# Slot timetable of the in-between jobs on the shared PSUM work bank in the cross-attention main loop

A Trainium2 kernel in raw Bass, reviewed for correctness before it was run.

## The reference

~~~python
import numpy as np
import jax
import jax.numpy as jnp
def _softmax(x, axis=-1):
    return jax.nn.softmax(x, axis=axis)
def _gelu(x):
    return jax.nn.gelu(x, approximate=True)
def _silu(x):
    return jax.nn.silu(x)
def _sigmoid(x):
    return jax.nn.sigmoid(x)
def _layernorm(x, axis=-1, eps=1e-05):
    m = jnp.mean(x, axis=axis, keepdims=True)
    v = jnp.var(x, axis=axis, keepdims=True)
    return (x - m) / jnp.sqrt(v + eps)
def _scatter_add(tgt, idx, src, axis=0):
    return tgt.at[idx].add(src)
def _segment_sum(src, seg, n):
    return jax.ops.segment_sum(src, seg, n)
kernel_name = 'mk_decoder_postln_d1_seqx_r4_60ae14'
def setup_inputs(seed: int=0):
    np.random.seed(seed)
    _w = jnp.asarray
    def _rec_inputs():
        import jax
        import jax.numpy as jnp
        _rk = jax.random.key(seed)
        x = -0.0005207 + 1.001 * jax.random.normal(jax.random.fold_in(_rk, 1), (8, 512, 256), jnp.float32)
        _lenS = 512 - jax.random.randint(jax.random.fold_in(_rk, 7), (8,), 0, max(1, 512 // 4) + 1, jnp.int32)
        _lenS2 = 1601 - jax.random.randint(jax.random.fold_in(_rk, 8), (8,), 0, max(1, 1601 // 4) + 1, jnp.int32)
        _ctx_1024P = jax.random.normal(jax.random.fold_in(_rk, 11), (8, 16, 256), jnp.float32)
        _ctx_1024c = jax.random.dirichlet(jax.random.fold_in(_rk, 511), 0.3 * jnp.ones((16,), jnp.float32), (8, 1601))
        _ctx_1024t = jnp.einsum('bsk,bkd->bsd', _ctx_1024c, _ctx_1024P)
        _ctx_1024t = _ctx_1024t * jax.lax.rsqrt(jnp.mean(jnp.square(_ctx_1024t)) + 1e-12) * 0.953939
        ctx_1024 = 2.81802e-05 + 1.00001 * (_ctx_1024t + 0.3 * jax.random.normal(jax.random.fold_in(_rk, 611), (8, 1601, 256), jnp.float32))
        _validS = jnp.arange(512)[None, :] < _lenS[:, None]
        _validS2 = jnp.arange(1601)[None, :] < _lenS2[:, None]
        _causal = jnp.tril(jnp.ones((512, 512), dtype=bool))
        mask_Bx1x1xS2_bf1 = jnp.ones((8, 1, 1, 1601), dtype=bool)
        return (x, ctx_1024, mask_Bx1x1xS2_bf1)
    x, ctx_1024, mask_Bx1x1xS2_bf1 = _rec_inputs()
    def _L0_attn_setup():
        import jax, jax.numpy as jnp
        import numpy as np
        DIMS, HEAD = (256, 16)
        HD = DIMS // HEAD
        MAX_ITER = 3
        B, T = (4, 512)
        def _ln(x, w, eps=1e-05):
            m = jnp.mean(x, axis=-1, keepdims=True)
            v = jnp.var(x, axis=-1, keepdims=True)
            return (x - m) * jax.lax.rsqrt(v + eps) * w
        key = jax.random.key(seed)
        ks = jax.random.split(key, 10)
        n = lambda k, s: jax.random.normal(k, s, jnp.float32) * 0.02
        z = lambda s: jnp.zeros(s, jnp.float32)
        o = lambda s: jnp.ones(s, jnp.float32)
        return {'x': jax.random.normal(ks[0], (B, T, DIMS), jnp.float32), 'Wq': n(ks[1], (DIMS, DIMS)), 'bq': z((DIMS,)), 'Wk': n(ks[2], (DIMS, DIMS)), 'Wv': n(ks[3], (DIMS, DIMS)), 'bv': z((DIMS,)), 'Wo': n(ks[4], (DIMS, DIMS)), 'bo': z((DIMS,)), 'lna_w': o((DIMS,)), 'lnc_w': o((HD,)), 'lnd_w': o((HD,)), 'Wlq': n(ks[5], (HD, HD)), 'blq': z((HD,)), 'Wlk': n(ks[6], (HD, HD)), 'blk': z((HD,)), 'Wlv': n(ks[7], (HD, HD)), 'blv': z((HD,)), 'temp': jnp.float32(1.0), 'threshold': jnp.float32(0.01), 'factor': jnp.float32(0.1)}
    _L0_attn_all = _L0_attn_setup()
    _L0_attn_in = {k: v for k, v in _L0_attn_all.items() if k in ('Wq', 'bq', 'Wk', 'Wv', 'bv', 'Wo', 'bo', 'lna_w', 'lnc_w', 'lnd_w', 'Wlq', 'blq', 'Wlk', 'blk', 'Wlv', 'blv', 'temp', 'threshold', 'factor')}
    del _L0_attn_all
    def _L0_xattn_setup():
        import jax, jax.numpy as jnp
        import numpy as np
        D_MODEL = 256
        N_HEADS = 16
        D_HEAD = D_MODEL // N_HEADS
        def _split_heads(x):
            B, L, D = x.shape
            return x.reshape(B, L, N_HEADS, D_HEAD).transpose(0, 2, 1, 3)
        key = jax.random.key(seed)
        ks = jax.random.split(key, 6)
        B, LQ, LK = (4, 128, 1024)
        scale = 1.0 / np.sqrt(D_MODEL)
        return {'q_in': jax.random.normal(ks[0], (B, LQ, D_MODEL), dtype=jnp.float32), 'mem': jax.random.normal(ks[1], (B, LK, D_MODEL), dtype=jnp.float32), 'mem_mask': jnp.ones((B, 1, 1, LK), dtype=bool), 'Wq': jax.random.normal(ks[2], (D_MODEL, D_MODEL), dtype=jnp.float32) * scale, 'Wk': jax.random.normal(ks[3], (D_MODEL, D_MODEL), dtype=jnp.float32) * scale, 'Wv': jax.random.normal(ks[4], (D_MODEL, D_MODEL), dtype=jnp.float32) * scale, 'Wo': jax.random.normal(ks[5], (D_MODEL, D_MODEL), dtype=jnp.float32) * scale}
    _L0_xattn_all = _L0_xattn_setup()
    _L0_xattn_in = {k: v for k, v in _L0_xattn_all.items() if k in ('Wq', 'Wk', 'Wv', 'Wo')}
    del _L0_xattn_all
    def _L0_ffn_setup():
        import jax, jax.numpy as jnp
        import numpy as np
        B, T, D, H, R, N = (16, 256, 256, 64, 64, 8)
        key = jax.random.key(seed)
        ks = jax.random.split(key, 8)
        s = lambda k, shape, fan: jax.random.normal(k, shape, jnp.float32) / np.sqrt(fan)
        return {'x': jax.random.normal(ks[0], (B, T, D), jnp.float32), 'W_base': s(ks[1], (D, D), D), 'b_base': jnp.zeros((D,), jnp.float32), 'W_enc': s(ks[2], (N, D, H), D), 'b_enc': jnp.zeros((N, H), jnp.float32), 'W_dec': s(ks[3], (N, H, D), H), 'b_dec': jnp.zeros((N, D), jnp.float32), 'W_down': s(ks[4], (N, D, R), D), 'b_down': jnp.zeros((N, R), jnp.float32), 'W_up': s(ks[5], (N, R, D), R), 'b_up': jnp.zeros((N, D), jnp.float32), 'connected_idx': jnp.arange(N, dtype=jnp.int32)}
    _L0_ffn_all = _L0_ffn_setup()
    _L0_ffn_in = {k: v for k, v in _L0_ffn_all.items() if k in ('W_base', 'b_base', 'W_enc', 'b_enc', 'W_dec', 'b_dec', 'W_down', 'b_down', 'W_up', 'b_up', 'connected_idx')}
    del _L0_ffn_all
    return {'x': x, 'ctx_1024': ctx_1024, 'mask_Bx1x1xS2_bf1': mask_Bx1x1xS2_bf1, 'L0_attn_Wq': _L0_attn_in['Wq'], 'L0_attn_bq': _L0_attn_in['bq'], 'L0_attn_Wk': _L0_attn_in['Wk'], 'L0_attn_Wv': _L0_attn_in['Wv'], 'L0_attn_bv': _L0_attn_in['bv'], 'L0_attn_Wo': _L0_attn_in['Wo'], 'L0_attn_bo': _L0_attn_in['bo'], 'L0_attn_lna_w': _L0_attn_in['lna_w'], 'L0_attn_lnc_w': _L0_attn_in['lnc_w'], 'L0_attn_lnd_w': _L0_attn_in['lnd_w'], 'L0_attn_Wlq': _L0_attn_in['Wlq'], 'L0_attn_blq': _L0_attn_in['blq'], 'L0_attn_Wlk': _L0_attn_in['Wlk'], 'L0_attn_blk': _L0_attn_in['blk'], 'L0_attn_Wlv': _L0_attn_in['Wlv'], 'L0_attn_blv': _L0_attn_in['blv'], 'L0_attn_temp': _L0_attn_in['temp'], 'L0_attn_threshold': _L0_attn_in['threshold'], 'L0_attn_factor': _L0_attn_in['factor'], 'L0_xattn_Wq': _L0_xattn_in['Wq'], 'L0_xattn_Wk': _L0_xattn_in['Wk'], 'L0_xattn_Wv': _L0_xattn_in['Wv'], 'L0_xattn_Wo': _L0_xattn_in['Wo'], 'L0_ffn_W_base': _L0_ffn_in['W_base'], 'L0_ffn_b_base': _L0_ffn_in['b_base'], 'L0_ffn_W_enc': _L0_ffn_in['W_enc'], 'L0_ffn_b_enc': _L0_ffn_in['b_enc'], 'L0_ffn_W_dec': _L0_ffn_in['W_dec'], 'L0_ffn_b_dec': _L0_ffn_in['b_dec'], 'L0_ffn_W_down': _L0_ffn_in['W_down'], 'L0_ffn_b_down': _L0_ffn_in['b_down'], 'L0_ffn_W_up': _L0_ffn_in['W_up'], 'L0_ffn_b_up': _L0_ffn_in['b_up'], 'L0_ffn_connected_idx': _L0_ffn_in['connected_idx']}
def reference(x, ctx_1024, mask_Bx1x1xS2_bf1, L0_attn_Wq, L0_attn_bq, L0_attn_Wk, L0_attn_Wv, L0_attn_bv, L0_attn_Wo, L0_attn_bo, L0_attn_lna_w, L0_attn_lnc_w, L0_attn_lnd_w, L0_attn_Wlq, L0_attn_blq, L0_attn_Wlk, L0_attn_blk, L0_attn_Wlv, L0_attn_blv, L0_attn_temp, L0_attn_threshold, L0_attn_factor, L0_xattn_Wq, L0_xattn_Wk, L0_xattn_Wv, L0_xattn_Wo, L0_ffn_W_base, L0_ffn_b_base, L0_ffn_W_enc, L0_ffn_b_enc, L0_ffn_W_dec, L0_ffn_b_dec, L0_ffn_W_down, L0_ffn_b_down, L0_ffn_W_up, L0_ffn_b_up, L0_ffn_connected_idx):
    import jax
    import jax.numpy as jnp
    def _L0_attn_ref(x, Wq, bq, Wk, Wv, bv, Wo, bo, lna_w, lnc_w, lnd_w, Wlq, blq, Wlk, blk, Wlv, blv, temp, threshold, factor):
        import jax, jax.numpy as jnp
        import numpy as np
        DIMS, HEAD = (256, 16)
        HD = DIMS // HEAD
        MAX_ITER = 3
        B, T = (4, 512)
        def _ln(x, w, eps=1e-05):
            m = jnp.mean(x, axis=-1, keepdims=True)
            v = jnp.var(x, axis=-1, keepdims=True)
            return (x - m) * jax.lax.rsqrt(v + eps) * w
        Bn, Tn, D = x.shape
        H, hd = (HEAD, HD)
        temp0 = jax.lax.stop_gradient(temp)
        thr = jax.lax.stop_gradient(threshold)
        fac = jax.lax.stop_gradient(factor)
        scale = hd ** (-0.25)
        xn = _ln(x, lna_w)
        q = (xn @ Wq.T + bq) * scale
        k = xn @ Wk.T * scale
        v = xn @ Wv.T + bv
        shp = lambda t: t.reshape(Bn, Tn, H, hd).transpose(0, 2, 1, 3)
        q, k, v = (shp(q), shp(k), shp(v))
        E = H
        sm_scale = 1.0 / float(np.sqrt(hd))
        qcur, kcur, vcur = (q, k, v)
        prev = jnp.zeros_like(q)
        attn_out = jnp.zeros_like(q)
        done = jnp.asarray(False)
        for it in range(MAX_ITER):
            ql = qcur[:, :, :E] @ Wlq.T + blq
            kl = kcur[:, :, :E] @ Wlk.T + blk
            vl = vcur[:, :, :E] @ Wlv.T + blv
            t_it = temp0 + 0.005 * it
            tscale = jnp.where((t_it != 1.0) & (t_it > 0), jax.lax.rsqrt(t_it), 1.0)
            qs = _ln(ql, lnc_w) * tscale
            ks_ = _ln(kl, lnd_w)
            logits = jnp.einsum('bhqd,bhkd->bhqk', qs, ks_) * sm_scale
            ai = jnp.einsum('bhqk,bhkd->bhqd', jax.nn.softmax(logits, axis=-1), vl)
            iter_out = jnp.zeros_like(qcur).at[:, :, :E].set(ai)
            diff = jnp.mean(jnp.abs(iter_out - prev))
            attn_out = jnp.where(done, attn_out, iter_out)
            done = done | (diff < thr + fac * diff) & (it > 0)
            prev = iter_out
            qcur = qcur + iter_out
            kcur, vcur = (kl, vl)
        out = attn_out.transpose(0, 2, 1, 3).reshape(Bn, Tn, D)
        return out @ Wo.T + bo
    def _L0_xattn_ref(q_in, mem, mem_mask, Wq, Wk, Wv, Wo):
        import jax, jax.numpy as jnp
        import numpy as np
        D_MODEL = 256
        N_HEADS = 16
        D_HEAD = D_MODEL // N_HEADS
        def _split_heads(x):
            B, L, D = x.shape
            return x.reshape(B, L, N_HEADS, D_HEAD).transpose(0, 2, 1, 3)
        q = _split_heads(q_in @ Wq.T)
        k = _split_heads(mem @ Wk.T)
        v = _split_heads(mem @ Wv.T)
        scores = jnp.einsum('bhqd,bhkd->bhqk', q, k) / jnp.sqrt(jnp.float32(D_HEAD))
        scores = jnp.where(mem_mask, scores, -jnp.inf)
        attn = jax.nn.softmax(scores, axis=-1)
        out = jnp.einsum('bhqk,bhkd->bhqd', attn, v)
        B, H, LQ, Dh = out.shape
        out = out.transpose(0, 2, 1, 3).reshape(B, LQ, H * Dh)
        return out @ Wo.T
    def _L0_ffn_ref(x, W_base, b_base, W_enc, b_enc, W_dec, b_dec, W_down, b_down, W_up, b_up, connected_idx):
        import jax, jax.numpy as jnp
        import numpy as np
        B, T, D, H, R, N = (16, 256, 256, 64, 64, 8)
        base = jnp.einsum('btd,de->bte', x, W_base) + b_base
        h = jax.nn.relu(jnp.einsum('btd,ndh->nbth', x, W_enc) + b_enc[:, None, None, :])
        recon = jnp.einsum('nbth,nhd->nbtd', h, W_dec) + b_dec[:, None, None, :]
        losses = jnp.mean((recon - x[None]) ** 2, axis=(2, 3))
        top1 = jnp.argmin(losses, axis=0)
        adp = connected_idx[top1]
        Wd, bd = (W_down[adp], b_down[adp])
        Wu, bu = (W_up[adp], b_up[adp])
        mid = jax.nn.relu(jnp.einsum('btd,bdr->btr', x, Wd) + bd[:, None, :])
        adapter_out = jnp.einsum('btr,brd->btd', mid, Wu) + bu[:, None, :]
        return base + adapter_out
    x = _layernorm(x + _L0_attn_ref(x, L0_attn_Wq, L0_attn_bq, L0_attn_Wk, L0_attn_Wv, L0_attn_bv, L0_attn_Wo, L0_attn_bo, L0_attn_lna_w, L0_attn_lnc_w, L0_attn_lnd_w, L0_attn_Wlq, L0_attn_blq, L0_attn_Wlk, L0_attn_blk, L0_attn_Wlv, L0_attn_blv, L0_attn_temp, L0_attn_threshold, L0_attn_factor), axis=-1)
    x = _layernorm(x + _L0_xattn_ref(x, ctx_1024, mask_Bx1x1xS2_bf1, L0_xattn_Wq, L0_xattn_Wk, L0_xattn_Wv, L0_xattn_Wo), axis=-1)
    x = _layernorm(x + _L0_ffn_ref(x, L0_ffn_W_base, L0_ffn_b_base, L0_ffn_W_enc, L0_ffn_b_enc, L0_ffn_W_dec, L0_ffn_b_dec, L0_ffn_W_down, L0_ffn_b_down, L0_ffn_W_up, L0_ffn_b_up, L0_ffn_connected_idx), axis=-1)
    return x
_drawn_inputs = setup_inputs
def setup_inputs(seed=0):
    import zlib
    import numpy as np
    out = dict(_drawn_inputs(seed))
    spreads = {'L0_attn_bq': (0.0, 0.8),
     'L0_attn_bv': (0.0, 0.8),
     'L0_attn_bo': (0.0, 0.1),
     'L0_attn_lna_w': (1.0, 0.6),
     'L0_attn_lnc_w': (1.0, 0.6),
     'L0_attn_lnd_w': (1.0, 0.6),
     'L0_attn_blq': (0.0, 0.8),
     'L0_attn_blk': (0.0, 0.8),
     'L0_attn_blv': (0.0, 0.8),
     'L0_ffn_b_base': (0.0, 0.1),
     'L0_ffn_b_enc': (0.0, 0.1),
     'L0_ffn_b_dec': (0.0, 0.1),
     'L0_ffn_b_down': (0.0, 0.1),
     'L0_ffn_b_up': (0.0, 0.1)}
    factors = {'L0_attn_Wq': 8.0,
     'L0_attn_Wk': 8.0,
     'L0_attn_Wv': 8.0,
     'L0_attn_Wo': 8.0,
     'L0_attn_Wlq': 8.0,
     'L0_attn_Wlk': 8.0,
     'L0_attn_Wlv': 8.0}
    for name, (base, spread) in spreads.items():
        noise = np.random.default_rng([zlib.crc32(name.encode()), seed]).standard_normal(out[name].shape)
        drawn = base * np.exp(spread * noise) if base else spread * noise
        out[name] = jnp.asarray(drawn.astype(out[name].dtype))
    for name, factor in factors.items():
        out[name] = (out[name] * factor).astype(out[name].dtype)
    return out
~~~

## The kernel before

This version passed the check below.

Parts that the change does not touch are left out, as marked.

~~~python
from contextlib import ExitStack
import concourse.bass as bass
from concourse import mybir
F32 = mybir.dt.float32
BF16 = mybir.dt.bfloat16
U8 = mybir.dt.uint8
I32 = mybir.dt.int32
ALU = mybir.AluOpType
ACT = mybir.ActivationFunctionType
AX = mybir.AxisListType
P = 128
B, T, D = 8, 512, 256
H, HD = 16, 16
S2 = 1601
QT = T // P
CH = D // P
HC = P // HD
GH = 4
NG = HC // GH
ITERS = 3
TOK = B * HD
EPS = 1e-5
SRING, MRING = 2, 2
NEG = -1e30
PARTS = 3
QPART = (0, 0, 1, 0, 1, 2)
KPART = (0, 1, 0, 2, 1, 0)
TOP = 3
ROW_A = (0, 64)
ROW_B = (51, 0)
R_MASK = (48, 112)
R_MAX = (49, 48)
ROWS = (99, 113)
TOP_ROWS = (slice(0, 49), slice(64, 113))
# ... lines 35 to 56 left out
def sbuf(nc, stack, name, shape, dt=F32):
    return stack.enter_context(nc.sbuf_tensor(name, shape, dt))
def program(nc, g):
    with ExitStack() as whole:
        g.sem = lambda name: whole.enter_context(nc.semaphore(name))
        banks = whole.enter_context(nc.psum_tensor("banks", [P, 6, T], F32))
# ... lines 63 to 66 left out
        g.av = whole.enter_context(nc.psum_tensor("values", [P, T], F32))
        g.W = whole.enter_context(nc.psum_tensor("work", [P, T], F32))
# ... lines 69 to 71 left out
        g.attn_dram = nc.dram_tensor("attn_dram", (B, HD, D), F32, kind="Internal").ap()
        g.part_dram = nc.dram_tensor("parts_dram", (CH, PARTS, P, T), BF16, kind="Internal").ap()
        g.kpart_dram = nc.dram_tensor("key_parts_dram", (CH, PARTS, P, S2), BF16, kind="Internal").ap()
        g.flat_dram = nc.dram_tensor("flat_dram", (2, SP_), BF16, kind="Internal").ap()
        g.mask_dram = nc.dram_tensor("mask_dram", (B, SP_), BF16, kind="Internal").ap()
        g.x1_dram = nc.dram_tensor("x1_dram", (B, T, D), F32, kind="Internal").ap()
        g.max_dram = nc.dram_tensor("max_dram", (2 * GH * QT, P), BF16, kind="Internal").ap()
        cross_attention_and_ffn(nc, g)
XKT = -(-S2 // P)
ROW_VECTORS = D + 5 * HD + ITERS + 2
COLUMNS = HC + TOK + 2 * CH
SP_ = XKT * P
PIECES = ((0, 401), (401, 400), (801, 400), (1201, 400))
NP = len(PIECES)
HP = HC // 2
WHOLE, REST = divmod(S2, T)
MAX_A_PAIR = QT * WHOLE + 1
MXG = GH // 2 * MAX_A_PAIR
MAX_A_SLOT = MXG // XKT
KBUF = 4
LEAD = 4
NE, EH, ER = 8, 64, 64
NPAIR = NE * EH // P
GROUPS = CH * NG
SLOTS = GROUPS * XKT
CHOOSE_STEPS = 11
PAIR = 2 * HD
PAIRS = TOK // PAIR
QUAD = P // PAIR
QUADS = H // QUAD
BQ_CENTRED, BK_CENTRED, BK, BV, LN_W = range(5)
N_BIAS = LN_W + ITERS
def short_self_attention(nc, g, s, view, beside):
# ... lines 105 to 202 left out
    SC = float(HD) ** -0.25
# ... lines 204 to 527 left out
            dve.wait_ge(root_ready, n)
            v.tensor_copy(rkx[:, first:end, :, :].rearrange("p n h d -> p (n h) d"),
                          rk[:, first:end, :].rearrange("p n h -> p (n h)").unsqueeze(2).broadcast_to(
                              [TOK, (end - first) * H, HD])).then_inc(rkx_ready, 1)
        def key_normed(it):
            dve.wait_ge(rkT_made, it + 1)
            src = bank[5][:, (it % 2) * D:(it % 2 + 1) * D]
            v.scalar_tensor_tensor(ck[:, it, :, :], ck[:, it, :, :], bcol[:, LN_W + it:LN_W + it + 1],
                                   src.rearrange("p (c t) -> p c t", c=CH), ALU.mult, ALU.mult).then_inc(ks_in, 1)
        def values_by_head(it):
            dve.wait_ge(vb_made, it + 1)
            v.tensor_tensor(vbd[it].rearrange("p n k (h d) -> p (n k) h d", d=HD),
                            g.banks[:, 3:5, :].rearrange("p b (m h d) -> p (b m) h d", h=QUAD, d=HD),
                            own_head[:].unsqueeze(1).unsqueeze(3).broadcast_to([P, PAIRS * QUADS, QUAD, HD]),
                            ALU.mult).then_inc(vb_in, 1)
        keys_squared(0)
        dve.wait_ge(vk_made, 1)
        v.tensor_scalar(rk[:, 0, :], bank[5][:, 0:H], 1.0 / HD, EPS, ALU.mult, ALU.add).then_inc(var_ready, 1)
        queries_squared(0)
        query_vars(0)
        beside("dve", "x stats")
        keys_squared(1)
        key_roots_wide(0, 1, 3)
        keys_squared(2)
        key_normed(0)
        dve.wait_ge(ks_in, 1)
        dve.wait_ge(stored, 16)
        for c in range(CH):
            v.tensor_tensor(ksM[0][:, c, :, :], ck[:, 0, c, :].unsqueeze(1).broadcast_to([P, HC, TOK]),
                            head[:].unsqueeze(2).broadcast_to([P, HC, TOK]), ALU.mult).then_inc(ksM_in, 1)
            if c == 0:
                dve.wait_ge(vk_made, 3)
                v.tensor_scalar(rk[:, 1:ITERS, :].rearrange("p n h -> p (n h)"), bank[1][:, D + H:D + ITERS * H], 1.0 / HD,
                                EPS, ALU.mult, ALU.add).then_inc(var_ready, 1)
        beside("dve", 0)
        sc3 = bank[0].rearrange("p (h t) -> p h t", t=PAIR)
        pr3 = pr.rearrange("p (h t) -> p h t", t=PAIR)
        for it in range(ITERS):
            if it:
                queries_squared(it)
                query_vars(it)
                if it == 1:
                    key_normed(2)
                beside("dve queries", it)
            if it == 2:
                dve.wait_ge(dsum_made, 1)
                link(v.tensor_scalar(diff[:], bank[2][:, 0:1], 1.0 / (B * T * D), None, ALU.mult))
                link(v.tensor_scalar(lim[:], diff[:], tf[:, 1:2], tf[:, 0:1], ALU.mult, ALU.add))
                link(v.tensor_tensor(keep[:], diff[:], lim[:], ALU.is_lt))
                link(v.tensor_scalar(other[:], keep[:], -1.0, 1.0, ALU.mult, ALU.add))
                link(v.tensor_scalar(outs[:, 1, :], outs[:, 1, :], keep[:], None, ALU.mult))
            dve.wait_ge(sc_made, it + 1)
            link(v.tensor_reduce(mx[:], sc3, AX.X, ALU.max))
            link(v.tensor_tensor(pr3, sc3, mx[:].unsqueeze(2).broadcast_to([TOK, H, PAIR]), ALU.subtract))
            dve.wait_ge(root_ready, (4, 7, 8)[it])
            v.tensor_tensor(pr3, pr3, rq[:].unsqueeze(2).broadcast_to([TOK, H, PAIR]), ALU.mult).then_inc(exp_ready, 1)
            if it == 0:
                key_roots_wide(1, 2, 5)
            values_by_head(it)
            if it == 0:
                key_normed(1)
            beside("dve scores", it)
            dve.wait_ge(exp_in, it + 1)
            link(v.tensor_reduce(rsum[:], pr3, AX.X, ALU.add))
            link(v.reciprocal(rsum[:], rsum[:]))
            dve.wait_ge(o_made, it + 1)
            v.tensor_tensor(outs[:, it, :].rearrange("p (h d) -> p h d", d=HD),
                            bank[2][:, 0:D].rearrange("p (h d) -> p h d", d=HD),
                            rsum[:].unsqueeze(2).broadcast_to([TOK, H, HD]), ALU.mult).then_inc(o_in, 1)
            if it < ITERS - 1:
                dve.wait_ge(oT_made, it + 1)
                v.scalar_tensor_tensor(qT, bank[2][:, D:2 * D].rearrange("p (c t) -> p c t", c=CH), bcol[:, BV:BV + 1], qT,
                                       ALU.add, ALU.add).then_inc(st_in, 1)
                if it == 0:
                    key_roots_wide(2, 3, 6)
                if it == 1:
                    v.tensor_tensor(adiff[:], outs[:, 1, :], outs[:, 0, :], ALU.subtract).then_inc(diff_ready, 1)
        dve.wait_ge(o_in, ITERS)
        v.scalar_tensor_tensor(xn[:], outs[:, 2, :], other[:], outs[:, 1, :], ALU.mult,
                               ALU.add).then_inc(sel_ready, 1)
        dve.wait_ge(selT_made, 1)
        v.tensor_scalar(xnT[:], bank[0][:, 0:D].rearrange("p (c t) -> p c t", c=CH), bcol[:, BV:BV + 1], None, ALU.add
                        ).then_inc(selT_in, 1)
        dve.wait_ge(proj_made, 1)
        beside("dve", "x")
        v.tensor_copy(proj[:], bank[1][:, 0:D]).then_inc(proj_in, 2)
    return self_sp, self_pool, self_act, self_pe, self_dve
def cross_attention_and_ffn(nc, g):
    sem, W, ident, ident_b, scores, pairs, av = g.sem, g.W, g.ident, g.ident_b, g.scores, g.max_scores, g.av
    Wb = W[:].bitcast(BF16)
    with ExitStack() as s:
        def sb(name, shape, dt=F32):
            return sbuf(nc, s, name, shape, dt)
        xqT, xkT, xvT, xoT, wbase = (sb(n, [P, CH, D]) for n in ("xqT", "xkT", "xvT", "xoT", "wbase"))
        wenc = sb("wenc", [P, CH, NE, EH])
        wdecT = sb("wdecT", [P, CH, NE * EH])
        gram = sb("gram", [P, NPAIR, P])
        wdb = sb("wdec_bdec", [P, NPAIR])
        bo = sb("bo_rows", [P, D])
        benc = sb("benc_cols", [P, NPAIR])
        bdec = sb("bdec_cols", [P, NE, CH])
        bsq = sb("bdec_squares", [P, CH, NE])
        cidx = sb("cidx", [P, NE], I32)
        cidxf = sb("cidx_f", [P, NE])
        iota = sb("iota", [P, NE])
        iotam = sb("iota_minus", [P, NE])
        minus2 = sb("minus_two", [P, P])
        halves = sb("halves", [P, 2])
        wdown = sb("wdown", [P, CH, ER])
        bdown = sb("bdown_col", [ER, 1])
        wup = sb("wup", [ER + 2, D])
        midT = sb("midT", [ER + 2, T])
        ctx = [sb("ctxT_a", [P, CH, S2])]
        kst = sb("xk_stacks", [P, CH, HP, 2, SP_], BF16)
        qst = sb("xq_stacks", [P, CH, HP, 2, T], BF16)
        vals = sb("xv_rows", [P, CH, XKT, HC, HD + 1])
        probs = sb("xprobs", [P, 2, GH, T])
        oS = sb("xo_unnormed", [P, T])
        rz = sb("xrsum", [P, QT, GH])
        nmp = sb("xneg_max_pieces", [P, 2, GH // 2, 2, QT, WHOLE + 1])
        nm = sb("xneg_max", [P, GH * QT])
        comb = sb("xneg_max_parts", [P, 2, GH * QT], BF16)
        mrow = sb("xneg_max_rows", [2 * GH * QT, P], BF16)
        kpart = sb("xk_parts", [P, KBUF, PARTS, PIECES[0][1]], BF16)
        krest = sb("xk_rest", [P, KBUF, PIECES[0][1]])
        qpart = sb("xq_parts", [P, PARTS, T], BF16)
        qrest = sb("xq_rest", [P, T])
        xa = sb("xa", [P, QT, D])
        at = sb("attn_rows", [HD, D])
        xT = sb("xT", [P, CH, T])
        ox = sb("ox", [P, QT, D])
        x2 = sb("x2", [P, QT, D])
        x2T = sb("x2T", [P, CH, T])
        hT = sb("hT", [P, NPAIR, T])
        err = sb("err", [P, 2, T])
        loss = sb("loss", [P, NPAIR])
        lrows = sb("loss_rows", [P, 1 + CH, NE])
        xsum = sb("x2_sums", [P, CH])
        l8 = sb("l8", [P, NE])
        pick = sb("pick", [P, NE])
        sc = sb("sc", [P, 4])
        adp = sb("adp", [1, 1], I32)
        stats = sb("xstats", [P, 2, QT, 6])
        meanvar = sb("xmeanvar", [P, 2, QT, 2])
        rstd = sb("xrstd", [P, 2, QT])
        loaded = sem("x_weights_in")
        zeroed = sem("x_zeroed")
        made = sem("x_made")
        exped = sem("x_exped")
        summed = sem("x_summed")
        evac = sem("x_values_out")
        x1_in = sem("x_x1_in")
        lrows_ready = sem("x_loss_rows")
        adp_ready = sem("x_adapter")
        adp_in = sem("x_adapter_in")
        out_done = sem("x_out")
        own = {e: sem(f"x_own_{e}") for e in ("dve", "pool")}
        def signals(stage):
            x1 = {w: {"x1": sem(f"{stage}_{w}_x1")} for w in ("meanvar", "rstd", "normed")}
            return {
                "mxd": sem(f"{stage}_max_made"),
                "mxr": sem(f"{stage}_max_read"),
                "comb_ready": sem(f"{stage}_max_parts"),
                "mrow_out": sem(f"{stage}_max_rows_out"),
                "max_in": sem(f"{stage}_max_in"),
                "w_full": sem(f"{stage}_work_full"),
                "w_free": sem(f"{stage}_work_free"),
                "khigh": sem(f"{stage}_k_high"),
                "kmid": sem(f"{stage}_k_mid"),
                "klow": sem(f"{stage}_k_low"),
                "qhigh": sem(f"{stage}_q_high"),
                "qmid": sem(f"{stage}_q_mid"),
                "qlow": sem(f"{stage}_q_low"),
                "qparts_out": sem(f"{stage}_q_parts_out"),
                "stacked": sem(f"{stage}_stacked_top"),
                "stacked_low": sem(f"{stage}_stacked_low"),
                "c_in": sem(f"{stage}_ctx_in"),
                "x_in": sem(f"{stage}_x_in"),
                "sum_ready": sem(f"{stage}_summed_x"),
                "x1_out": sem(f"{stage}_x1_out"),
                "kparts_out": [sem(f"{stage}_k_parts_out{i}") for i in range(KBUF)],
                "mv_ready": x1["meanvar"], "rstd_ready": x1["rstd"], "normed": x1["normed"],
            }
        front, loop = signals("front"), signals("loop")
        loop["mv_ready"]["x2"], loop["rstd_ready"]["x2"] = sem("x_meanvar_x2"), sem("x_rstd_x2")
        loop["normed"]["x2"] = sem("x_normed_x2")
        on = dict(front)
        NOW, NEXT, PREV = 0, 1, -1
        IN_BETWEEN = {
            1: ("otr", 3, PREV), 2: ("oT", 0, PREV), 4: ("oT", 1, PREV), 8: ("x1T", 0, NEXT), 10: ("max", 1, NOW),
            11: ("x1T", 1, NEXT), 12: ("x2T", 0, PREV), 14: ("otr", 0, NOW), 16: ("x2T", 1, PREV), 18: ("v", 3, NOW),
            23: ("max", 2, NOW), 27: ("otr", 1, NOW), 35: ("loss", 0, PREV), 36: ("max", 3, NOW),
            41: ("otr", 2, NOW), 49: ("max", 0, NEXT),
        }
        SLOT_END = [
            (("kproj", 0, NEXT), 1), (("kproj", 1, NEXT), 1), (("v", 0, NOW), 2), (("xo", 0, PREV), 2),
            (("xo", 1, PREV), 2), (("v", 1, NOW), 2), (("kproj", 2, NEXT), 1), (("kproj", 3, NEXT), 1),
            (("qproj", 0, NEXT), 2), (("v", 2, NOW), 2), (("enc", 0, PREV), 2), (("gram", 0, PREV), 2),
            (("enc", 1, PREV), 2), (("kproj", 4, NEXT), 1), (("gram", 1, PREV), 2), (("enc", 2, PREV), 2),
            (("gram", 2, PREV), 3), (("enc", 3, PREV), 2), (("gram", 3, PREV), 2), (("kproj", 5, NEXT), 1),
            (("kproj", 6, NEXT), 1), (("kproj", 7, NEXT), 1), (("v", 4, NEXT), 2), (("v", 5, NEXT), 2),
            (("mid", 0, PREV), 2), (("y", 0, PREV), 2), (("y", 1, PREV), 2), (("v", 6, NEXT), 2),
            (("qproj", 1, NEXT), 2), (("v", 7, NEXT), 1),
        ]
        AT_END = [(job, part, parts) for job, parts in SLOT_END for part in range(parts)]
        assert len(AT_END) == SLOTS
        IN_FIRST_BATCH = {("xo", 0): ("wdT", 0, 0), ("xo", 1): ("wdT", 1, 0), ("enc", 0): ("gw", 0, 0),
                          ("gram", 0): ("gw", 1, 0), ("enc", 1): ("gw", 2, 0), ("gram", 1): ("gw", 3, 0)}
        FIRST_VALUES = (("v", 0, 0), ("v", 1, 0))
        def norm_steps(step, what, first, last, rel):
            return [(step, what, q, rel) for q in range(first, last)]
        def choose_steps(first, last):
            return [("choose", "adapter", n, PREV) for n in range(first, last)]
        VECTOR_WORK = {
            2: norm_steps("stats", "x1", 0, 2, NEXT), 3: norm_steps("stats", "x1", 2, 4, NEXT),
            4: [("aggr", "x1", 0, NEXT)], 5: norm_steps("apply", "x1", 0, 2, NEXT),
            6: norm_steps("apply", "x1", 2, 4, NEXT), 7: norm_steps("stats", "x2", 0, 2, PREV),
            8: norm_steps("stats", "x2", 2, 4, PREV), 9: [("aggr", "x2", 0, PREV)],
            10: norm_steps("apply", "x2", 0, 2, PREV), 11: norm_steps("apply", "x2", 2, 4, PREV),
            35: choose_steps(0, 4), 36: choose_steps(4, 8), 37: choose_steps(8, CHOOSE_STEPS),
            45: norm_steps("stats", "y", 0, 2, PREV), 47: norm_steps("stats", "y", 2, 4, PREV),
            48: [("aggr", "y", 0, PREV)], 49: norm_steps("apply", "y", 0, 2, PREV),
            50: norm_steps("apply", "y", 2, 4, PREV),
        }
        def there(b, rel):
            return 0 <= b + rel < B
        def job_of(entry, b):
            name, i, rel = entry
            if b == 0 and rel == PREV:
                return IN_FIRST_BATCH.get((name, i))
            if b == 0 and (name, i, b + rel) in FIRST_VALUES:
                return None
            return (name, i, b + rel) if there(b, rel) else None
        def in_between(sl):
            b, t = divmod(sl, SLOTS)
            return job_of(IN_BETWEEN[t], b) if t in IN_BETWEEN else None
        def at_end(sl):
            b, t = divmod(sl, SLOTS)
            entry, part, parts = AT_END[t]
            return job_of(entry, b), part, parts
        def ends_at(sl):
            job, part, parts = at_end(sl)
            return job if part == parts - 1 else None
        def vector_work_at(sl):
            b, t = divmod(sl, SLOTS)
            return [(step, what, q, b + rel) for step, what, q, rel in VECTOR_WORK.get(t, []) if there(b, rel)]
        def work_in_order():
            for sl in range(B * SLOTS):
                job, part, parts = at_end(sl)
                for one in (in_between(sl), job if part == 0 else None):
                    if one:
                        yield one
        PE_BESIDE = {"scores": {1: [(("kproj", 2, 0), 0, 1)], 2: [(("qproj rest", 0, 0), 0, 1)]},
                     "values": {0: [(("kproj", 1, 0), 0, 2)], 1: [(("kproj", 3, 0), 0, 2)]},
                     "turned": {0: [(("kproj", 1, 0), 1, 2)], 1: [(("kproj", 3, 0), 1, 2)]}}
        VECTOR_BESIDE = {"": {0: ("kproj", 0, 0)}, "queries": {1: ("kproj", 1, 0), 2: ("kproj", 3, 0)},
                         "scores": {1: ("kproj", 2, 0), 2: ("qproj rest", 0, 0)}}
        BESIDE = [("kproj", i, 0) for i in range(NP)] + [("qproj rest", 0, 0)]
        AFTER = [("x1T head", 0, 0), ("qproj head", 0, 0)]
        BETWEEN_TILES = {5: ("kproj", 4, 0), 8: ("kproj", 5, 0), 11: ("v", 4, 0), 14: ("kproj", 6, 0), 17: ("v", 5, 0),
                         20: ("kproj", 7, 0), 22: ("v", 6, 0), 24: ("qproj", 1, 0), MXG + 1: ("max", 0, 0),
                         MXG + 2: ("v", 7, 0), MXG + 4: ("v", 0, 0), MXG + 6: ("v", 1, 0)}
        FIRST = Phase(True, [*BESIDE, *AFTER, *BETWEEN_TILES.values()])
        last = B - 1
        MAIN = Phase(False, work_in_order())
        def uses_before(i, b):
            return 2 * (b - 1) + i
        def pe_begin(ph, job):
            taken = ph.order.before(job)
            if taken:
                nc.tensor.wait_ge(on["w_free"], taken)
            elif not ph.first:
                nc.tensor.wait_ge(front["w_free"], len(FIRST.order.names))
        def transposes(W, src, c):
            for q in range(QT):
                last = nc.tensor.transpose(W[:, q * P:(q + 1) * P], src[:, q, c * P:(c + 1) * P], ident[:])
            return last
        def units(part, parts, n):
            return range(n * part // parts, n * (part + 1) // parts)
        def rows_of(W, lhs, rhs, half, these, extra=None):
            steps = CH + (extra is not None)
            for n in these:
                i, c = divmod(n, steps)
                q = 2 * half + i
                left, right = (lhs[:, c, q * P:(q + 1) * P], rhs[:, c, :]) if c < CH else (
                    extra[0][:, q * P:(q + 1) * P], extra[1][:])
                last = nc.tensor.matmul(W[:, i * D:(i + 1) * D], left, right, start=c == 0, stop=c == steps - 1)
            return last
        def pe_job(ph, job, part=0, parts=1):
            pe = nc.tensor
            name, i, b = job
            if part == 0:
                pe_begin(ph, job)
            W = g.W[:]
            if name == "x1T":
                pe.wait_ge(on["normed"]["x1"], max(b, 1))
                last = transposes(W, xa, i)
            elif name == "x1T head":
                pe.wait_ge(on["normed"]["x1"], 2)
                for c in range(CH):
                    last = pe.transpose(W[:, c * P:(c + 1) * P], xa[:, 0, c * P:(c + 1) * P], ident[:])
            elif name in ("qproj rest", "qproj head"):
                if name == "qproj rest":
                    pe.wait_ge(rest_in, CH)
                else:
                    pe.wait_ge(on["w_free"], ph.order.after(("x1T head", 0, 0)))
                some = slice(P, T) if name == "qproj rest" else slice(0, P)
                for kin in range(CH):
                    last = pe.matmul(W[:, some], xqT[:, kin, i * P:(i + 1) * P], xT[:, kin, some],
                                     start=kin == 0, stop=kin == CH - 1)
            elif name == "oT":
                last = transposes(W, ox, i)
            elif name == "x2T":
                pe.wait_ge(on["normed"]["x2"], 2 * b + 1)
                last = transposes(W, x2, i)
            elif name == "xo":
                if part == 0:
                    pe.wait_ge(on["w_free"], ph.order.after(("oT", 1, b)))
                last = rows_of(W, x2T, xoT, i, units(part, parts, 2 * CH))
            elif name == "y":
                if part == 0:
                    pe.wait_ge(on["w_free"], ph.order.after(("mid", 0, b)))
                last = rows_of(W, x2T, wbase, i, units(part, parts, 2 * (CH + 1)), (midT, wup))
            elif name == "kproj":
                c, piece = divmod(i, NP)
                k0, n = PIECES[piece]
                pe.wait_ge(on["c_in"], 16 * max(b, 1))
                for kin in units(part, parts, CH):
                    last = pe.matmul(W[:, 0:n], xkT[:, kin, c * P:(c + 1) * P], ctx[b % 2][:, kin, k0:k0 + n],
                                     start=kin == 0, stop=kin == CH - 1)
            elif name == "qproj":
                if part == 0 and not ph.first:
                    pe.wait_ge(on["w_free"], ph.order.after(("x1T", 1, b)))
                for kin in units(part, parts, CH):
                    last = pe.matmul(W[:], xqT[:, kin, i * P:(i + 1) * P], xT[:, kin, :],
                                     start=kin == 0, stop=kin == CH - 1)
            elif name == "v":
                c = (i // 4 + 1) % CH
                first = 4 * (i % 4)
                for n in units(part, parts, CH * (min(first + 4, XKT) - first)):
                    tt, kin = first + n // CH, n % CH
                    rows = min(P, S2 - tt * P)
                    last = pe.matmul(W[0:rows, (tt - first) * P:(tt - first + 1) * P],
                                     ctx[b % 2][:, kin, tt * P:tt * P + rows], xvT[:, kin, c * P:(c + 1) * P],
                                     start=kin == 0, stop=kin == CH - 1)
            elif name == "enc":
                if part == 0:
                    pe.wait_ge(on["w_free"], ph.order.after(("x2T", 1, b)))
                for kin in units(part, parts, CH):
                    last = pe.matmul(W[:], wenc[:, kin, 2 * i:2 * i + 2, :].rearrange("p n h -> p (n h)"),
                                     x2T[:, kin, :], start=kin == 0, stop=kin == CH - 1)
            elif name == "gram":
                for kin in units(part, parts, CH + 1):
                    if kin < CH:
                        last = pe.matmul(W[:], wdecT[:, kin, i * P:(i + 1) * P], x2T[:, kin, :], start=kin == 0, stop=False)
                    else:
                        pe.wait_ge(on["w_free"], ph.order.after(("enc", i, b)))
                        last = pe.matmul(W[:], gram[:, i, :], hT[:, i, :], start=False, stop=True)
            elif name == "loss":
                pe.wait_ge(lrows_ready, b + 1)
                for n in range(1 + CH):
                    last = pe.matmul(W[:, 0:NE], minus2[:], lrows[:, n, :], start=n == 0, stop=n == CH)
            elif name == "mid":
                if part == 0:
                    pe.wait_ge(adp_in, 64 * (b + 1))
                for kin in units(part, parts, CH):
                    last = pe.matmul(W[0:ER, :], wdown[:, kin, :], x2T[:, kin, :], start=kin == 0, stop=kin == CH - 1)
            elif name == "max":
                pe.wait_ge(on["comb_ready"], max(GROUPS * b + i, 1))
                last = pe.transpose(Wb[0:2 * GH * QT, 0:P], comb[:].rearrange("p a b -> p (a b)"), ident_b[:])
            elif name == "otr":
                pe.wait_ge(evac, GROUPS * b + i + 1)
                last = transposes(W, oS[:].rearrange("p (q n) -> p q n", q=QT), 0)
            elif name == "wdT":
                pe.wait_ge(loaded, N_LOADS)
                for n in units(part, parts, NPAIR):
                    last = pe.transpose(W[:, n * P:(n + 1) * P], wdec[:, n, i * P:(i + 1) * P], ident[:])
            elif name == "gw":
                if part == 0:
                    pe.wait_ge(on["w_free"], ph.order.after(("wdT", 1, 0)))
                for n in units(part, parts, 2 * CH):
# ... lines 909 to 914 left out
        AHEAD = MAX_A_SLOT * LEAD
# ... lines 916 to 939 left out
        NTOP = 2 * 2 * TOP + 2
        NLOW = 2 * 2 * (len(QPART) - TOP)
# ... lines 942 to 995 left out
        def act_job(ph, job):
            act = nc.scalar
            name, i, b = job
            on_scalar = ("oT", "x1T", "x2T", "kproj", "qproj", "enc", "mid", "wdT", "gw", "x1T head", "qproj rest",
                         "qproj head")
            if name not in on_scalar and not (ph.first and name == "v"):
                return
            act.wait_ge(on["w_full"], ph.order.after(job))
            W = g.W[:]
            if name == "x1T":
                act.activation(xT[:, i, :], W[:], ACT.Copy).then_inc(on["w_free"], 1)
            elif name == "oT":
                act.activation(x2T[:, i, :], W[:], ACT.Copy).then_inc(on["w_free"], 1)
            elif name == "x2T":
                act.activation(x2T[:, i, :], W[:], ACT.Copy, accum_out=xsum[:, i:i + 1]).then_inc(on["w_free"], 1)
            elif name == "enc":
                act.activation(hT[:, i, :], W[:], ACT.Relu, bias=benc[:, i:i + 1]).then_inc(on["w_free"], 1)
            elif name == "mid":
                act.activation(midT[0:ER, :], W[0:ER, :], ACT.Relu, bias=bdown[:]).then_inc(on["w_free"], 1)
            elif name == "x1T head":
                act.activation(xT[:, :, 0:P], W[:, 0:CH * P].rearrange("p (c t) -> p c t", c=CH), ACT.Copy
                               ).then_inc(on["w_free"], 1)
# ... lines 1018 to 1083 left out
        def act_values_out(m):
            nc.scalar.wait_ge(summed, XKT * (m + 1))
            if m:
                b, i = divmod(m - 1, GROUPS)
                nc.scalar.wait_ge(on["w_full"], MAIN.order.after(("otr", i, b)))
            nc.scalar.activation(oS[:], av[:], ACT.Copy).then_inc(evac, 1)
        def act_exp(m, t, j):
# ... lines 1091 to 1180 left out
        def dve_job(ph, job):
            v = nc.vector
            name, i, b = job
            on_vector = ("kproj", "qproj", "xo", "y", "gram", "loss", "max", "otr", "qproj rest", "qproj head")
            if name not in on_vector and not (name == "v" and not ph.first):
                return
            v.wait_ge(on["w_full"], ph.order.after(job))
            W = g.W[:]
# ... lines 1189 to 1244 left out
            elif name == "max":
# ... lines 1246 to 1250 left out
                v.tensor_copy(mrow[:], Wb[0:2 * GH * QT, 0:P]).then_inc(on["w_free"], 1)
            elif name == "otr":
                w4 = W[:].rearrange("p (q j r) -> p q j r", q=QT, r=2 * HD)
                dve_link(v.reciprocal(rz[:], w4[:, :, :, HD]))
# ... lines 1255 to 1346 left out
        def sp_load_x(b):
            if b > 1:
                nc.sync.wait_ge(on["x1_out"], 16 * (b - 1))
                nc.sync.wait_ge(on["w_free"], MAIN.order.after(("x1T", 1, b - 1)))
            nc.sync.dma_start(xa[:], g.x[b].rearrange("(q p) d -> p q d", p=P)).then_inc(on["x_in"], 16)
            nc.sync.dma_start(at[:], g.attn_dram[b]).then_inc(on["x_in"], 16)
# ... lines 1353 to 1463 left out
        N_REST = sum(not with_head(x) for x in range(MXG))
        REST_TOK, HEAD_TOK = slice(P, T), slice(0, P)
# ... lines 1466 to 1470 left out
        N_LOADS = 16 * (3 + CH + 1 + 5)
        N_ZEROS = 11
        N_FLAT = 16 * 5
        NTOP_FIRST = 3 * 2 * TOP + 2
        TOP_PARTS = (0, 1)
# ... lines 1476 to 1667 left out
        view = {
            "x": rows_view(0), "proj": rows_view(1), "xn": rows_view(2), "xnT": two(rows_view(3)),
            "qT": two(rows_view(0)), "cq": two(rows_view(2)),
            "wq": x2T[:, 0, :].rearrange("p (c d) -> p c d", c=CH), "wk": x2T[:, 1, :].rearrange("p (c d) -> p c d", c=CH),
            "wv": ox[:, 0:2, :], "wo": ox[:, 2:4, :],
            "rowt": qst[0:1, 1, :, :, :].rearrange("p h e n -> p (h e n)").bitcast(F32)[:, 0:N_BIAS * P].rearrange(
# ... lines 1674 to 1680 left out
            "vbd": [one.rearrange("p c t -> p (c t)").rearrange("p (n k m) -> p n k m", n=PAIRS, k=QUADS)
                    for one in (x2T[:], err[:], hT[:, 2:4, :])],
            "rkx": wdecT[:].rearrange("p c m -> p (c m)")[:, 0:ITERS * D].rearrange("p (n h d) -> p n h d", n=ITERS, d=HD),
            "pr": oS[:], "pT": spare(1, 0, T).rearrange("p (k t) -> p k t", t=TOK),
# ... lines 1685 to 1752 left out
        def pe_front(pe):
            self_pe(pe)
            for n, (of, x) in enumerate(first_pairs):
# ... lines 1756 to 1758 left out
                if n == 2:
                    pe_job(FIRST, ("x1T head", 0, 0))
                if n == 3:
                    pe_job(FIRST, ("qproj head", 0, 0))
# ... lines 1763 to 1783 left out
        def pe_tail(pe):
# ... lines 1785 to 1793 left out
            for i in range(2):
                rows_of(tail_w[i], x2T, xoT, i, range(2 * CH)).then_inc(t_xo_made, 1)
            for q in range(QT):
                pe.wait_ge(t_normed, q + 1)
# ... lines 1798 to 1801 left out
            for kin in range(CH):
                pe.wait_ge(t_x2T_in, kin + 1)
                for i in range(NPAIR):
                    one = pe.matmul(tail_enc[i], wenc[:, kin, 2 * i:2 * i + 2, :].rearrange("p n h -> p (n h)"),
                                    x2T[:, kin, :], start=kin == 0, stop=kin == CH - 1)
                    if kin == CH - 1:
                        one.then_inc(t_enc_made, 1)
            for i in range(NPAIR):
                for kin in range(CH):
                    pe.matmul(tail_gram[i], wdecT[:, kin, i * P:(i + 1) * P], x2T[:, kin, :], start=kin == 0, stop=False)
            for i in range(NPAIR):
                pe.wait_ge(t_enc_in, i + 1)
                pe.matmul(tail_gram[i], gram[:, i, :], hT[:, i, :], start=False, stop=True).then_inc(t_gram_made, 1)
            def base(i):
                for n in range(2 * CH):
                    half, c = divmod(n, CH)
                    q = 2 * i + half
                    pe.matmul(tail_y[i][:, half, :], x2T[:, c, q * P:(q + 1) * P], wbase[:, c, :],
                              start=c == 0, stop=False)
            base(0)
# ... lines 1822 to 1827 left out
            for i in range(2):
                for kin in range(CH):
                    one = pe.matmul(tail_mid[i][0:ER, 0:T // 2], wdown[:, kin, :], x2T[:, kin, i * T // 2:(i + 1) * T // 2],
                                    start=kin == 0, stop=kin == CH - 1)
                one.then_inc(t_mid_made, 1)
# ... lines 1833 to 1840 left out
        def act_tail(act):
            a = nc.scalar
            act.wait_ge(t_oT_made, 1)
            a.activation(x2T[:, 0, :], tail_w[0], ACT.Copy).then_inc(t_oT_in[0], 1)
            for c in range(CH):
                act.wait_ge(t_x2T_made, c + 1)
                a.activation(x2T[:, c, :], tail_w[c], ACT.Copy, accum_out=xsum[:, c:c + 1]).then_inc(t_x2T_in, 1)
            for i in range(NPAIR):
                act.wait_ge(t_enc_made, i + 1)
# ... lines 1850 to 1854 left out
        def dve_tail(dve):
# ... lines 1856 to 1874 left out
            dve.wait_ge(t_oT_made, 2)
            v.tensor_copy(x2T[:, 1, :], tail_w[1]).then_inc(t_oT_in[1], 1)
            dve.wait_ge(x1_in, 16 * B)
            for i in range(2):
# ... lines 1879 to 1992 left out
def kernel(**inputs):
# ... lines 1994 to 1998 left out
    g = Shared({k[3:]: nc.dram_tensor(k, v.shape, mybir.dt.from_np(v.dtype), kind="ExternalInput").ap()
                for k, v in arrays.items()})
    g.out = nc.dram_tensor("out_dram", (B, T, D), F32, kind="ExternalOutput").ap()
# ... lines 2002 to 2005 left out
~~~

## The change

The main loop runs 52 slots per batch and fits small PE jobs into them, all through the one PSUM work bank `W`. This version moves the first transpose of the previous batch's `x2` one slot later. That leaves more distance from the two vector slots (10 and 11) that apply the layer norm to `x2`, so the PE is less likely to stall on `normed`. The job lists for the PE, Activation and the vector engine are generated from the same tables, so their `w_full` and `w_free` counts follow automatically.

~~~diff
--- before.py
+++ after.py
@@ -714,9 +714,9 @@
         on = dict(front)
         NOW, NEXT, PREV = 0, 1, -1
         IN_BETWEEN = {
             1: ("otr", 3, PREV), 2: ("oT", 0, PREV), 4: ("oT", 1, PREV), 8: ("x1T", 0, NEXT), 10: ("max", 1, NOW),
-            11: ("x1T", 1, NEXT), 12: ("x2T", 0, PREV), 14: ("otr", 0, NOW), 16: ("x2T", 1, PREV), 18: ("v", 3, NOW),
+            11: ("x1T", 1, NEXT), 13: ("x2T", 0, PREV), 14: ("otr", 0, NOW), 16: ("x2T", 1, PREV), 18: ("v", 3, NOW),
             23: ("max", 2, NOW), 27: ("otr", 1, NOW), 35: ("loss", 0, PREV), 36: ("max", 3, NOW),
             41: ("otr", 2, NOW), 49: ("max", 0, NEXT),
         }
         SLOT_END = [
~~~

## The check

The check is the build for the chip, then a run in the instruction-level simulator with its race detector on. The run must end, and the outputs must be finite and agree with the reference within bounds. The ways it can end:

A. it passes
B. a data race: two accesses to the same memory (SBUF, PSUM or DRAM) that nothing orders, a PSUM bank conflict among them
C. a semaphore race: a wait that different increments can meet, or an increment or clear that is not ordered with a wait and can change what the wait sees
D. deadlock or hang: instructions wait on each other for ever, whether the build finds the cycle, the simulator stops, or the run times out
E. NaN or inf turns up in an output or on the way
F. wrong values: finite, but they differ from the reference by more than the check allows
G. a read of memory that was never written or still holds another tile's data, or an access out of bounds
H. the build refuses the kernel: no space, an operand or instruction that the hardware rules do not allow, or a check of the builder such as low-precision accumulation
I. the chip stops the program with an error

## The review, before the run

The edit changes only the key of `("x2T", 0, PREV)` in `IN_BETWEEN`, from 12 to 13. What matters is what else holds `W` around that slot.

**Timetable.** Expanding `SLOT_END` into `AT_END` gives:
- slots 0 and 1: kproj 0 and 1
- 2–3: v 0
- 4–5: xo 0
- 6–7: xo 1
- 8–9: v 1
- 10: kproj 2
- 11: kproj 3
- 12–13: qproj 0
- 14–15: v 2
- 16–17: enc 0

The list still totals 52, so `assert len(AT_END) == SLOTS` holds. Every other `IN_BETWEEN` key (1, 2, 4, 8, 10, 11, 14, 16, 18, 23, 27, 35, 36, 41, 49) falls on a slot whose end job is at part 0. Slot 13 is part 1 of 2 of `("qproj", 0, NEXT)`. The new key is the only one that lands inside a split job.

**Ownership of `W`.** `pe_begin` makes each job wait for all earlier jobs to be evacuated: `nc.tensor.wait_ge(on["w_free"], taken)` with `taken = ph.order.before(job)`. Order comes from `work_in_order`, which yields the in-between job first and then an end job only `if part == 0`. The old order was x2T 0, qproj 0. The new order is qproj 0 (slot 12), x2T 0 (slot 13).

**PE stream at batch 1, slots 12 and 13.** Batch 0 has no x2T, because `IN_FIRST_BATCH` has no such key, so it runs through. Taking one `w_free` per job, as `len(FIRST.order.names)` implies, MAIN has 31 jobs in batch 0: 10 in between and 21 at slot ends. Batch 1 adds 14 more through kproj 3 in slot 11, making 45.
- Slot 12: qproj 0 for batch 2, part 0. It waits for `w_free >= 45`, which is met. It issues the kin 0 matmul with `start=True`, `stop=False`.
- Slot 13, in between: x2T 0 for batch 0. `before` is now 46, so the PE waits for `w_free >= 46`.
- Slot 13, end: qproj 0, part 1, the kin 1 matmul, after which `w_full` can rise for qproj.

The 46th `w_free` is qproj's own evacuation. That evacuation first waits for `on["w_full"]` to reach `order.after(qproj)`, which is 46. Only part 1 can complete that count, and part 1 stands behind the blocked wait in the same in-order PE stream. The PE therefore waits on itself through the evacuating engine.

The lines that emit a slot on the PE are omitted, but the old table fixes the order. Slot 10 ends with kproj 2, slot 11 has x1T 1 in between and ends with kproj 3. An in-between job must therefore follow the previous slot's end and precede its own slot's end.

If the wait were absent, the transposes would overwrite the half-accumulated query projection in all 512 columns of `W`. The placement is wrong either way.

**Checked and found safe.**
- `x2` is normalised in slots 10 and 11, and x2T waits on `normed["x2"] >= 2 * b + 1`. Later is no worse.
- `x2T` is rewritten after xo has read the old oT contents: xo 1 ends at slot 7.
- enc 0 starts in slot 16, after x2T 1, and still waits for `after(("x2T", 1, b))`.
- qproj 0 needs `xT`. Both x1T jobs (slots 8 and 11) precede slot 12, and its `after(("x1T", 1, b))` wait can be met.
- The last batch has no NEXT qproj, so slot 13 would be harmless there, but batch 1 comes first.
- Shapes, dtypes, SBUF space and numerics do not change.

The least trusted place is the PE wait in `pe_begin` for x2T 0 at batch 1, slot 13. A hidden build assertion on split jobs is the main alternative.

A 2%, B 2%, C 1%, D 91%, E 0%, F 2%, G 0%, H 2%, I 0%.

Forecast: D

## The result

The version deadlocked.

~~~text
DeadlockException: Deadlock detected!
simulate(): machine quiescent with 23 timeline(s) still parked — deadlock:
  core 0 I-11590: parked on DeviceAcquire { device: Engine { engine: Activation, component: WAIT_STAGE }, role: OTHER, parts: DeviceParts { mask: 65535, mode: 0 } }
  core 0 I-11590: parked on SemWait { wait: SyncWait { sync_type: semaphore, id: 148, ant_name: Some("loop_work_full"), wait_mode: sem_ge_imm, wait_value: Some(47), wait_reg: None }, receive_overhead_ns: 8 }
  core 0 I-11592: parked on DeviceAcquire { device: Engine { engine: Activation, component: WAIT_STAGE }, role: OTHER, parts: DeviceParts { mask: 65535, mode: 0 } }
  core 0 I-11594: parked on DeviceAcquire { device: Engine { engine: Activation, component: WAIT_STAGE }, role: OTHER, parts: DeviceParts { mask: 65535, mode: 0 } }
  core 0 I-11596: parked on DeviceAcquire { device: Engine { engine: Activation, component: WAIT_STAGE }, role: OTHER, parts: DeviceParts { mask: 65535, mode: 0 } }
  core 0 I-16175: parked on SemWait { wait: SyncWait { sync_type: semaphore, id: 143, ant_name: Some("loop_max_made"), wait_mode: sem_ge_imm, wait_value: Some(131), wait_reg: None }, receive_overhead_ns: 7 }
  core 0 I-16177: parked on DeviceAcquire { device: Engine { engine: DVE, component: WAIT_STAGE }, role: OTHER, parts: DeviceParts { mask: 65535, mode: 0 } }
  core 0 I-16180: parked on DeviceAcquire { device: Engine { engine: DVE, component: WAIT_STAGE }, role: OTHER, parts: DeviceParts { mask: 65535, mode: 0 } }
  core 0 I-19063: parked on SemWait { wait: SyncWait { sync_type: semaphore, id: 154, ant_name: Some("loop_q_mid"), wait_mode: sem_ge_imm, wait_value: Some(3), wait_reg: None }, receive_overhead_ns: 35 }
  core 0 I-19065: parked on DeviceAcquire { device: Engine { engine: Pool, component: WAIT_STAGE }, role: OTHER, parts: DeviceParts { mask: 65535, mode: 0 } }
  core 0 I-19067: parked on DeviceAcquire { device: Engine { engine: Pool, component: WAIT_STAGE }, role: OTHER, parts: DeviceParts { mask: 65535, mode: 0 } }
  core 0 I-19069: parked on DeviceAcquire { device: Engine { engine: Pool, component: WAIT_STAGE }, role: OTHER, parts: DeviceParts { mask: 65535, mode: 0 } }
  core 0 I-19071: parked on DeviceAcquire { device: Engine { engine: Pool, component: WAIT_STAGE }, role: OTHER, parts: DeviceParts { mask: 65535, mode: 0 } }
  core 0 I-19073: parked on DeviceAcquire { device: Engine { engine: Pool, component: WAIT_STAGE }, role: OTHER, parts: DeviceParts { mask: 65535, mode: 0 } }
[cut]
~~~

## The repair

A later version passed the same check. Against the failing version:

~~~diff
--- before.py
+++ after.py
@@ -709,19 +709,19 @@
                 "mv_ready": x1["meanvar"], "rstd_ready": x1["rstd"], "normed": x1["normed"],
             }
         front, loop = signals("front"), signals("loop")
         loop["mv_ready"]["x2"], loop["rstd_ready"]["x2"] = sem("x_meanvar_x2"), sem("x_rstd_x2")
         loop["normed"]["x2"] = sem("x_normed_x2")
         on = dict(front)
         NOW, NEXT, PREV = 0, 1, -1
         IN_BETWEEN = {
             1: ("otr", 3, PREV), 2: ("oT", 0, PREV), 4: ("oT", 1, PREV), 8: ("x1T", 0, NEXT), 10: ("max", 1, NOW),
-            11: ("x1T", 1, NEXT), 13: ("x2T", 0, PREV), 14: ("otr", 0, NOW), 16: ("x2T", 1, PREV), 18: ("v", 3, NOW),
+            11: ("x1T", 1, NEXT), 12: ("x2T", 0, PREV), 14: ("otr", 0, NOW), 16: ("x2T", 1, PREV), 18: ("v", 3, NOW),
             23: ("max", 2, NOW), 27: ("otr", 1, NOW), 35: ("loss", 0, PREV), 36: ("max", 3, NOW),
             41: ("otr", 2, NOW), 49: ("max", 0, NEXT),
         }
         SLOT_END = [
             (("kproj", 0, NEXT), 1), (("kproj", 1, NEXT), 1), (("v", 0, NOW), 2), (("xo", 0, PREV), 2),
             (("xo", 1, PREV), 2), (("v", 1, NOW), 2), (("kproj", 2, NEXT), 1), (("kproj", 3, NEXT), 1),
             (("qproj", 0, NEXT), 2), (("v", 2, NOW), 2), (("enc", 0, PREV), 2), (("gram", 0, PREV), 2),
             (("enc", 1, PREV), 2), (("kproj", 4, NEXT), 1), (("gram", 1, PREV), 2), (("enc", 2, PREV), 2),
             (("gram", 2, PREV), 3), (("enc", 3, PREV), 2), (("gram", 3, PREV), 2), (("kproj", 5, NEXT), 1),
@@ -735,21 +735,21 @@
                           ("gram", 0): ("gw", 1, 0), ("enc", 1): ("gw", 2, 0), ("gram", 1): ("gw", 3, 0)}
         FIRST_VALUES = (("v", 0, 0), ("v", 1, 0))
         def norm_steps(step, what, first, last, rel):
             return [(step, what, q, rel) for q in range(first, last)]
         def choose_steps(first, last):
             return [("choose", "adapter", n, PREV) for n in range(first, last)]
         VECTOR_WORK = {
             2: norm_steps("stats", "x1", 0, 2, NEXT), 3: norm_steps("stats", "x1", 2, 4, NEXT),
             4: [("aggr", "x1", 0, NEXT)], 5: norm_steps("apply", "x1", 0, 2, NEXT),
-            6: norm_steps("apply", "x1", 2, 4, NEXT), 7: norm_steps("stats", "x2", 0, 2, PREV),
-            8: norm_steps("stats", "x2", 2, 4, PREV), 9: [("aggr", "x2", 0, PREV)],
-            10: norm_steps("apply", "x2", 0, 2, PREV), 11: norm_steps("apply", "x2", 2, 4, PREV),
+            6: norm_steps("apply", "x1", 2, 4, NEXT) + norm_steps("stats", "x2", 0, 2, PREV),
+            7: norm_steps("stats", "x2", 2, 4, PREV), 8: [("aggr", "x2", 0, PREV)],
+            9: norm_steps("apply", "x2", 0, 2, PREV), 10: norm_steps("apply", "x2", 2, 4, PREV),
             35: choose_steps(0, 4), 36: choose_steps(4, 8), 37: choose_steps(8, CHOOSE_STEPS),
             45: norm_steps("stats", "y", 0, 2, PREV), 47: norm_steps("stats", "y", 2, 4, PREV),
             48: [("aggr", "y", 0, PREV)], 49: norm_steps("apply", "y", 0, 2, PREV),
             50: norm_steps("apply", "y", 2, 4, PREV),
         }
         def there(b, rel):
             return 0 <= b + rel < B
         def job_of(entry, b):
             name, i, rel = entry
~~~

## Which parts matter

Each of these was run through the same check:

- only the part of the repair at lines 718 to 718 (from `11: ("x1T", 1, NEXT), 13: ("x2T", 0, PREV), 14: ("otr", 0, NOW), 16: (`) of the failing version: passed the check
- only the part of the repair at lines 744 to 746 (from `6: norm_steps("apply", "x1", 2, 4, NEXT), 7: norm_steps("stats", "x2",`) of the failing version: deadlocked, as before

## Why

The fault is the new key in `IN_BETWEEN`, `13: ("x2T", 0, PREV)`. `SLOT_END` gives `("qproj", 0, NEXT)` two parts, which fall in slots 12 and 13. Slot 13 holds part 1, so the transpose now stands between the two halves of a matmul group that occupies all of the shared bank `W`.

Job numbers come from `work_in_order`, which yields a split job at its first part (`job if part == 0`). Batch 0 has no x2T and yields 31 jobs. In batch 1, 14 more follow through kproj 3 in slot 11, making 45. The query projection for batch 2 is then number 46 and x2T 0 for batch 0 is number 47. In the old table, x2T was 46 and the projection 47.

The order on the PE in batch 1 is:
1. Slot 12: `pe_begin` for the projection waits for `w_free` at 45, and the kin 0 matmul is issued.
2. Slot 13, in between: `pe_begin` for x2T waits for `w_free` at 46 (`nc.tensor.wait_ge(on["w_free"], taken)`).
3. The x2T transposes, whose increment would be the 46th of `w_full`, if each job gives one.
4. Slot 13, end: the kin 1 matmul, which completes the projection.

The in-between job must come before the end job of its slot. Otherwise, in the passing version, kproj 1 in slot 1 would wait for the evacuation of an otr 3 not yet issued.

The waiter is step 2. It needs the projection evacuated, and the projection is finished only at step 4, behind the wait in the same stream.

The evacuating side cannot help. `ends_at` returns a job only at `part == parts - 1`, so Activation, whose list holds both jobs, would meet x2T of slot 13 before the projection that ends in slot 13, if it takes a slot's in-between job first. The tool agrees: Activation is parked on `loop_work_full` with `wait_value: Some(47)`, which is exactly `order.after` of x2T 0. That count needs the increments of steps 3 and 4, both behind step 2.

Two other lines fit:
- The vector engine waits for `loop_max_made` at 131. With `MAX_A_SLOT` = 26 // 13 = 2 per slot, 131 is the first of slot index 65 = 52 + 13, if counting starts at slot 0.
- Pool waits for `loop_q_mid` at 3. Two query projections belong to batch 0's slots, so the third is the one left half done, if each gives one increment.

In the repair, line 718 removes the fault. Key 12 puts x2T before part 0 of the projection. x2T then waits for 45, and the projection waits for x2T's evacuation, as `work_in_order` numbers them. That part alone passed. It is a cure: no wait is dropped, and the projection's two matmuls again run with no other job on `W` between them.

The `VECTOR_WORK` lines have nothing to do with the deadlock; alone, they deadlocked as before. With line 718 they move the `x2` normalisation one slot earlier, so a slot lies between the last apply (10) and x2T (12).

The printed message is cut and shows no PE wait, so the wait at 46 is deduced from the code. It is also unsettled which engine increments `w_free` for the projection: `qproj` is in both `on_scalar` and `on_vector`, and its branches are left out.

## On a chip

It would very likely hang on a chip too, since the cycle is made of ordinary semaphore waits in each engine's own instruction stream. The Trainium skill's page "Debugging Trainium Hangs" names an unsatisfiable set of semaphore waits as a usual cause of kernel hangs. No chip run is shown.

## The review in hindsight

The review was right. The deciding step was expanding `SLOT_END` and seeing that the new key "is the only one that lands inside a split job". It then counted 45 jobs and set the wait for 46 ahead of part 1 in the PE stream. It also reached batch 1 as the first batch that fails, and it fixed the order within a slot from the old table.

There is one small flaw. It wrote that "Only part 1 can complete that count", the count of 46 on `w_full`. The x2T transposes come before part 1 on the PE, so with one increment per job theirs would be the 46th; they too stand behind the blocked wait. The tool shows Activation held at 47, the number of x2T, which needs both increments.

Jobs are numbered at the first part but drained at the last, and a job placed between the parts inverts the two orders. That is a further fault of the placement, and the review did not name it. The verdict does not change.

## What to carry to other kernels

When a timetable slots jobs into one shared buffer, check each moved entry against jobs that span several slots, not only against the producers and consumers of its own data. Compare the place where a job gets its sequence number with the place where it is finished and drained; where each job waits for all lower numbers, a job put between the two waits for something that stands behind it in its own engine's stream. Number the jobs up to the first trip that contains the moved one and write out both waits. To gain distance from a producer, moving the producer earlier can be safe where moving the consumer later is not, as the later version that passed shows.
